# Rescheduled lead-in pieces, fast V projection extended to head group 1, and a tail epilogue that uses the spare xnT columns as scratch

A Trainium2 kernel in Tile, reviewed for correctness before it was run.

## The reference

~~~python
import numpy as np
import jax
import jax.numpy as jnp
def _softmax(x, axis=-1):
    return jax.nn.softmax(x, axis=axis)
def _gelu(x):
    return jax.nn.gelu(x, approximate=True)
def _silu(x):
    return jax.nn.silu(x)
def _sigmoid(x):
    return jax.nn.sigmoid(x)
def _layernorm(x, axis=-1, eps=1e-05):
    m = jnp.mean(x, axis=axis, keepdims=True)
    v = jnp.var(x, axis=axis, keepdims=True)
    return (x - m) / jnp.sqrt(v + eps)
def _scatter_add(tgt, idx, src, axis=0):
    return tgt.at[idx].add(src)
def _segment_sum(src, seg, n):
    return jax.ops.segment_sum(src, seg, n)
kernel_name = 'mk_prb_d1_jaxref_r8_60bc6a'
def setup_inputs(seed: int=0):
    np.random.seed(seed)
    _w = jnp.asarray
    def _L0_attn_setup():
        import jax, jax.numpy as jnp
        import numpy as np
        H = 16
        D = 128
        key = jax.random.key(seed)
        k1, k2, k3 = jax.random.split(key, 3)
        B, S, dim = (2, 256, 256)
        x = jax.random.normal(k1, (B, S, dim), dtype=jnp.float32)
        Wqkv = jax.random.normal(k2, ((H + 2 * H) * D, dim), dtype=jnp.float32) * 0.02
        Wout = jax.random.normal(k3, (dim, H * D), dtype=jnp.float32) * 0.02
        return {'x': x, 'Wqkv': Wqkv, 'Wout': Wout}
    _L0_attn_in = _L0_attn_setup()
    def _L0_ffn_setup():
        import jax, jax.numpy as jnp
        import numpy as np
        EPS = 1e-08
        def _quantize(w):
            gamma = jnp.mean(jnp.abs(w))
            return jnp.clip(jnp.round(w / (gamma + EPS)), -1.0, 1.0)
        def _bitlinear(x, w):
            return jnp.matmul(x, _quantize(w).T)
        key = jax.random.key(seed)
        k1, k2, k3, k4 = jax.random.split(key, 4)
        d, h = (256, 704)
        x = jax.random.normal(k1, (4, 256, d), dtype=jnp.float32)
        w1 = jax.random.normal(k2, (h, d), dtype=jnp.float32)
        w2 = jax.random.normal(k3, (h, d), dtype=jnp.float32)
        w3 = jax.random.normal(k4, (d, h), dtype=jnp.float32)
        return {'x': x, 'w1': w1, 'w2': w2, 'w3': w3}
    _L0_ffn_in = _L0_ffn_setup()
    _d = {'L0_attn_x': _L0_attn_in['x'], 'L0_attn_Wqkv': _L0_attn_in['Wqkv'], 'L0_attn_Wout': _L0_attn_in['Wout'], 'L0_ffn_w1': _L0_ffn_in['w1'], 'L0_ffn_w2': _L0_ffn_in['w2'], 'L0_ffn_w3': _L0_ffn_in['w3']}
    _x0 = _d['L0_attn_x']
    _d['L0_attn_x'] = jax.random.normal(jax.random.fold_in(jax.random.key(seed), 1), (1, 2048, 256), dtype=_x0.dtype)
    del _x0
    return _d
def reference(L0_attn_x, L0_attn_Wqkv, L0_attn_Wout, L0_ffn_w1, L0_ffn_w2, L0_ffn_w3):
    def _L0_attn_ref(x, Wqkv, Wout):
        import jax, jax.numpy as jnp
        import numpy as np
        H = 16
        D = 128
        B, S, _ = x.shape
        qkv = jnp.einsum('bsd,ed->bse', x, Wqkv)
        qkv = qkv.reshape(B, S, 3 * H, D)
        q = qkv[:, :, :H]
        k = qkv[:, :, H:2 * H]
        v = qkv[:, :, 2 * H:]
        logits = jnp.einsum('bqhd,bkhd->bhqk', q, k) * D ** (-0.5)
        w = jax.nn.softmax(logits.astype(jnp.float32), axis=-1).astype(logits.dtype)
        out = jnp.einsum('bhqk,bkhd->bqhd', w, v).reshape(B, S, H * D)
        return jnp.einsum('bse,de->bsd', out, Wout)
    def _L0_ffn_ref(x, w1, w2, w3):
        import jax, jax.numpy as jnp
        import numpy as np
        EPS = 1e-08
        def _quantize(w):
            gamma = jnp.mean(jnp.abs(w))
            return jnp.clip(jnp.round(w / (gamma + EPS)), -1.0, 1.0)
        def _bitlinear(x, w):
            return jnp.matmul(x, _quantize(w).T)
        x1 = _bitlinear(x, w1)
        x2 = _bitlinear(x, w2)
        hidden = jax.nn.sigmoid(x1) * x2
        return _bitlinear(hidden, w3)
    x = L0_attn_x
    xn = _layernorm(x, axis=-1)
    x = x + _L0_attn_ref(xn, L0_attn_Wqkv, L0_attn_Wout) + _L0_ffn_ref(xn, L0_ffn_w1, L0_ffn_w2, L0_ffn_w3)
    return x
_drawn_inputs = setup_inputs
def setup_inputs(seed=0):
    import zlib
    import numpy as np
    out = dict(_drawn_inputs(seed))
    spreads = {}
    factors = {'L0_attn_Wqkv': 8.0, 'L0_attn_Wout': 8.0}
    for name, (base, spread) in spreads.items():
        noise = np.random.default_rng([zlib.crc32(name.encode()), seed]).standard_normal(out[name].shape)
        drawn = base * np.exp(spread * noise) if base else spread * noise
        out[name] = jnp.asarray(drawn.astype(out[name].dtype))
    for name, factor in factors.items():
        out[name] = (out[name] * factor).astype(out[name].dtype)
    return out
~~~

## The kernel before

This version passed the check below.

~~~python
from contextlib import ExitStack
import concourse.bass as bass
import concourse.tile as tile
from concourse import mybir
from concourse.masks import make_identity
from concourse._compat import with_exitstack
F32 = mybir.dt.float32
F32R = mybir.dt.float32r
AF = mybir.ActivationFunctionType
ALU = mybir.AluOpType
AX = mybir.AxisListType
LN_EPS = 1e-05
Q_EPS = 1e-08
@with_exitstack
def layernorm_attention_bitffn_kernel(
    ctx: ExitStack,
    tc: tile.TileContext,
    x: bass.AP,
    wqkvT: bass.AP,
    woutT: bass.AP,
    w1T: bass.AP,
    w2T: bass.AP,
    w3T: bass.AP,
    out: bass.AP,
):
    nc = tc.nc
    P = 128
    S, DM = x.shape
    FF = w1T.shape[1]
    D = P
    HD = woutT.shape[0]
    H = HD // D
    KC = DM // P
    QB = 512
    NB = S // QB
    TB = QB // P
    NKT = S // P
    KQ = NKT // TB
    HALF = S // 2
    FC = -(-FF // P)
    G = 2
    SCALE = D ** -0.5
    LEAD = TB + 2
    const = ctx.enter_context(tc.tile_pool(name="const", bufs=1))
    wpool = ctx.enter_context(tc.tile_pool(name="wpool", bufs=1))
    kvpool = ctx.enter_context(tc.tile_pool(name="kvpool", bufs=2))
    small = ctx.enter_context(tc.tile_pool(name="small", bufs=4))
    ps_s = ctx.enter_context(tc.tile_pool(name="ps_s", bufs=3, space=bass.MemoryType.PSUM))
    ps_av = ctx.enter_context(tc.tile_pool(name="ps_av", bufs=1, space=bass.MemoryType.PSUM))
    ps_m = ctx.enter_context(tc.tile_pool(name="ps_m", bufs=1, space=bass.MemoryType.PSUM))
    ident = const.tile([P, P], F32, tag="ident", name="ident")
    make_identity(nc, ident)
    xnT = const.tile([P, KC, S], F32, tag="xnT", name="xnT")
    weights = {}
    lead_in = True
    def load_weights(g: int, what: str, queue=nc.sync):
        if what == "o":
            w = wpool.tile([P, G, DM], F32, tag="wvo", name=f"wo{g}")
            src = woutT[g * G * D : (g + 1) * G * D, :].rearrange("(h p) e -> p h e", p=P)
        else:
            tag = "wvo" if what == "v" else f"w{what}"
            w = wpool.tile([P, KC, G * D], F32, tag=tag, name=f"w{what}{g}")
            lo = "qkv".index(what) * HD + g * G * D
            src = wqkvT[:, lo : lo + G * D].rearrange("(c p) e -> p c e", p=P)
        queue.dma_start(w, src)
        weights[g, what] = w
    banks = []
    def bank(shape, name: str):
        pool, tag = ((ps_m, "m"), (ps_av, "av"))[len(banks) % 2] if lead_in else (ps_m, "m")
        banks.append(name)
        return pool.tile(shape, F32, tag=tag, name=name)
    kTs, qTs, vs = {}, {}, {}
    xnT_k = xnT.rearrange("p d (k j r) -> p d j k r", j=P // 32, r=32)
    def k_piece(h: int, c: int):
        if c == 0:
            kTs[h] = kvpool.tile([P, S], F32, tag="kT", name=f"kT{h}")
        w = weights[h // G, "k"]
        pm = bank([P, QB], f"pk{h}_{c}")
        for d in range(KC):
            nc.tensor.matmul(
                pm, w[:, d, bass.ts(h % G, D)], xnT_k[:, d, c],
                start=(d == 0), stop=(d == KC - 1),
            )
        nc.scalar.copy(kTs[h][:, bass.ts(c, QB)], pm)
    def q_piece(h: int, c: int):
        w = weights[h // G, "q"]
        pm = bank([P, QB], f"pq{h}_{c}")
        for d in range(KC):
            nc.tensor.matmul(
                pm, w[:, d, bass.ts(h % G, D)], xnT[:, d, bass.ts(c, QB)],
                start=(d == 0), stop=(d == KC - 1),
            )
        qT = kvpool.tile([P, QB], F32, tag="qT", name=f"qT{h}_{c}", bufs=NB + 2)
        nc.scalar.activation(qT, pm, AF.Copy, scale=SCALE)
        qTs[h, c] = qT
    ws, ts = {}, {}
    def weight_sums(h: int):
        wk, wq = (weights[h // G, i][:, :, bass.ts(h % G, D)] for i in "kq")
        w = wpool.tile([P, 4, D], F32, tag="ws", name=f"ws{h}")
        add, sub = ALU.add, ALU.subtract
        nc.gpsimd.tensor_tensor(w[:, 0], wq[:, 0], wq[:, 1], add)
        nc.gpsimd.tensor_tensor(w[:, 1], w[:, 0], wk[:, 0], sub)
        nc.gpsimd.tensor_tensor(w[:, 2], wk[:, 0], wq[:, 0], sub)
        nc.gpsimd.tensor_tensor(w[:, 3], wk[:, 1], w[:, 1], sub)
        ws[h] = w
    def x_sums(c: int):
        t = apool.tile([P, 4, QB], F32, tag=f"t{c}", name=f"t{c}", bufs=1)
        x00, x10 = (xnT[:, d, bass.ts(c, QB)] for d in range(KC))
        x01, x11 = (xnT[:, d, bass.ts(c + 1, QB)] for d in range(KC))
        for i, (a, b) in enumerate(((x01, x00), (x11, t[:, 0]), (x11, x01), (x10, t[:, 1]))):
            nc.gpsimd.tensor_tensor(t[:, i], a, b, ALU.subtract)
        ts[c] = t
    def fast_product(h: int, b: int, i: int, second: bool):
        c = b // 2 * 2
        wk, wq = (weights[h // G, i][:, :, bass.ts(h % G, D)] for i in "kq")
        w, t = ws[h], ts[c]
        x00, x10 = (xnT[:, d, bass.ts(c, QB)] for d in range(KC))
        x11 = xnT[:, 1, bass.ts(c + 1, QB)]
        lhs, rhs = {
            (0, 0): ((wk[:, 0], x00), (w[:, 1], t[:, 1])),
            (0, 1): ((w[:, 2], t[:, 2]), (wq[:, 1], t[:, 3])),
            (1, 0): ((w[:, 0], t[:, 0]), (w[:, 3], x11)),
            (1, 1): ((wk[:, 1], x10),),
        }[b % 2, i][second]
        pm = ps_m.tile([P, QB], F32, tag="m", name=f"pw{h}_{b}_{i}_{int(second)}")
        nc.tensor.matmul(pm, lhs, rhs, start=True, stop=True)
        return pm
    def fast_read(h: int, b: int, i: int, second: bool, pm):
        c = b // 2 * 2
        if (b % 2, i) == (0, 0):
            if not second:
                if c == 0:
                    kTs[h] = kvpool.tile([P, S], F32, tag="kT", name=f"kT{h}")
                for j in range(2):
                    qTs[h, c + j] = kvpool.tile(
                        [P, QB], F32, tag="qT", name=f"qT{h}_{c + j}", bufs=NB + 2
                    )
        k0, k1 = (
            kTs[h].rearrange("p (j k r) -> p k j r", j=P // 32, r=32)[:, j * TB : (j + 1) * TB]
            for j in (c, c + 1)
        )
        q0, q1 = qTs[h, c], qTs[h, c + 1]
        pk = pm.rearrange("p (k j r) -> p k j r", j=P // 32, r=32)
        def q_sum(q, base):
            nc.vector.scalar_tensor_tensor(q, pm, SCALE, base, ALU.mult, ALU.add)
        def k_sum(k, base):
            nc.vector.tensor_tensor(k, pk, base, ALU.add)
        if (b % 2, i) == (0, 0):
            if not second:
                nc.vector.tensor_copy(k0, pk)
            else:
                k_sum(k1, k0)
        elif (b % 2, i) == (0, 1):
            if not second:
                q_sum(q1, q0)
            else:
                q_sum(q0, q1)
        elif (b % 2, i) == (1, 0):
            if not second:
                q_sum(q1, q1)
            k_sum(k1, k1)
        else:
            k_sum(k0, k0)
    def fast_scaled(h: int, b: int):
        c = b // 2 * 2
        k1 = kTs[h].rearrange("p (j k r) -> p k j r", j=P // 32, r=32)[:, (c + 1) * TB : (c + 2) * TB]
        q0 = qTs[h, c].rearrange("p (k j r) -> p k j r", j=P // 32, r=32)
        nc.vector.tensor_scalar(q0, k1, SCALE, None, ALU.mult)
    NV = NKT // 2
    osums = const.tile([P, 2, DM // P, QB], F32, tag="osums", name="osums")
    o3 = const.tile([P, 3, QB], F32, tag="o3", name="o3")
    rinvs = [
        [const.tile([P, 32], F32, tag=f"r{i}{j}", name=f"r{i}{j}") for j in range(2)]
        for i in range(2)
    ]
    def v_piece(g: int, i: int):
        w = weights[g, "v"]
        pm = bank([P, 2, G * D], f"pv{g}_{i}")
        for j in range(2):
            for d in range(KC):
                nc.tensor.matmul(
                    pm[:, j, :], xnT[:, d, bass.ts(2 * i + j, P)], w[:, d, :],
                    start=(d == 0), stop=(d == KC - 1),
                )
        for j in range(G):
            nc.scalar.copy(v_tile(g * G + j)[:, 2 * i : 2 * i + 2], pm[:, :, bass.ts(j, D)])
    def v_tile(h: int):
        if h == 1:
            return osums.rearrange("p b e (k d) -> p (b e k) d", d=D)
        if h not in vs:
            vs[h] = kvpool.tile([P, NKT, D], F32, tag="v", name=f"v{h}", bufs=3)
        return vs[h]
    def v_sums(g: int):
        wv = weights[g, "v"]
        sums_of(wv[:, :, D:], wv[:, :, :D], f"wvs{g}")
    def sums_of(k, q, name: str):
        w = wpool.tile([P, 4, D], F32, tag="wx", name=name)
        nc.gpsimd.tensor_tensor(w[:, 0], q[:, 0], q[:, 1], ALU.add)
        nc.gpsimd.tensor_tensor(w[:, 1], w[:, 0], k[:, 0], ALU.subtract)
        nc.gpsimd.tensor_tensor(w[:, 2], k[:, 0], q[:, 0], ALU.subtract)
        nc.gpsimd.tensor_tensor(w[:, 3], k[:, 1], w[:, 1], ALU.subtract)
        wxs[name] = w
    def fast_v_product(g: int, m: int, second: bool):
        half, m = divmod(m, NB)
        wv, w, t = weights[g, "v"], wxs[f"wvs{g}"], ts[2 * half]
        x00, x10 = (xnT[:, d, bass.ts(2 * half, QB)] for d in range(KC))
        x11 = xnT[:, 1, bass.ts(2 * half + 1, QB)]
        lhs, rhs = (
            ((wv[:, 0, D:], x00), (w[:, 1], t[:, 1])),
            ((w[:, 2], t[:, 2]), (wv[:, 1, :D], t[:, 3])),
            ((w[:, 0], t[:, 0]), (w[:, 3], x11)),
            ((wv[:, 1, D:], x10),),
        )[m][second]
        pm = ps_m.tile([P, QB], F32, tag="m", name=f"pvw{g}_{half}_{m}_{int(second)}")
        nc.tensor.matmul(pm, lhs, rhs, start=True, stop=True)
        return pm
    def v_half(h: int, half: int):
        return v_tile(h)[:, half * NKT // 2 : (half + 1) * NKT // 2]
    def fast_v_read(g: int, m: int, second: bool, pm):
        half, m = divmod(m, NB)
        q, k = (
            v_half(g * G + i, half).rearrange("p k d -> p (k d)").rearrange(
                "p (j k r) -> p k j r", j=P // 32, r=32
            )
            for i in range(G)
        )
        k0, k1, q0, q1 = k[:, :TB], k[:, TB:], q[:, :TB], q[:, TB:]
        pm = pm.rearrange("p (k j r) -> p k j r", j=P // 32, r=32)
        if (m, second) == (0, False):
            nc.vector.tensor_copy(k0, pm)
            return
        todo = {
            (0, True): ((k1, k0),), (1, False): ((q1, k1),), (1, True): ((q0, q1),),
            (2, False): ((q1, q1), (k1, k1)), (2, True): ((k1, k1),), (3, False): ((k0, k0),),
        }[m, second]
        for o, i in todo:
            nc.vector.tensor_tensor(o, pm, i, ALU.add)
    def v_exchanged(h: int, half: int):
        v = v_half(h, half).rearrange("p k d -> p (k d)")
        for j in range(P // 32):
            for q in range(P // 32):
                nc.gpsimd.dma_start(
                    v_part[q // 2][bass.ts(j, 32), bass.ts(q % 2, S // 8)],
                    v[bass.ts(q, 32), bass.ts(j, S // 8)],
                )
    def v_transposed(h: int, half: int):
        v = v_half(h, half).rearrange("p k (q r) -> p q k r", r=32)
        for u in range(2):
            nc.vector.transpose(
                v[:, 2 * u : 2 * u + 2], v_part[u].rearrange("p (q k r) -> p q k r", q=2, r=32)
            )
    wxs, v_part = {}, [xnT[:, 0, bass.ts(c, QB)] for c in (1, 3)]
    ppool = ctx.enter_context(tc.tile_pool(name="ppool", bufs=2))
    front = ExitStack()
    fw = front.enter_context(tc.tile_pool(name="ffw", bufs=1))
    ys = [fw.tile([P, TB, DM], F32, tag=f"y{c}", name=f"y{c}") for c in range(NB)]
    away = ctx.enter_context(tc.tile_pool(name="away", bufs=1, space=bass.MemoryType.DRAM))
    yds = [away.tile([P, DM // P, QB], F32, tag=f"yd{c}", name=f"yd{c}") for c in range(NB)]
    ods = [
        [away.tile([P, QB], F32, tag=f"od{h}_{c}", name=f"od{h}_{c}") for c in range(NB)]
        for h in range(2 * G)
    ]
    rds = [away.tile([TB, P], F32, tag=f"rd{i}", name=f"rd{i}") for i in range(2)]
    def loads(fraw):
        def load_x(c: int, lo: int, hi: int, queue):
            queue.dma_start(
                ys[c][:, lo:hi],
                x[c * QB + lo * P : c * QB + hi * P, :].rearrange("(t p) d -> p t d", p=P),
            )
        load_x(0, 0, 1, nc.sync)
        load_x(0, 1, 2, nc.scalar)
        load_weights(0, "v")
        load_x(0, 2, TB, nc.scalar)
        load_x(1, 0, 2, nc.sync)
        load_x(1, 2, TB, nc.scalar)
        load_weights(0, "q")
        load_x(2, 0, TB, nc.sync)
        load_x(3, 0, TB, nc.sync)
        raw = []
        for i, src in enumerate((w1T, w2T)):
            w = fraw.tile([P, KC, FF], F32, tag=f"w{i}", name=f"w{i}s")
            nc.sync.dma_start(w, src.rearrange("(c p) f -> p c f", p=P))
            raw.append(w)
        w = fraw.tile([P, FC, DM], F32, tag="w2", name="w2s")
        whole = FF // P
        rest = FF - whole * P
        if rest:
            nc.gpsimd.memset(w[:LAST, whole, :], 0.0)
        nc.sync.dma_start(
            w[:, :whole, :], w3T[: whole * P, :].rearrange("(c p) e -> p c e", p=P)
        )
        if rest:
            nc.sync.dma_start(w[LAST:, whole, :], w3T[whole * P :, :])
        raw.append(w)
        load_weights(0, "k")
        return raw
    xns = {}
    def normalized(fraw, c: int, t0: int = 0, t1: int = TB):
        y = ys[c]
        m = t1 - t0
        mv = fraw.tile([P, m, 2], F32, tag=f"mv{m}", name=f"mv{c}_{t0}", bufs=2)
        for t in range(t0, t1):
            st = fraw.tile([P, 6], F32, tag="st", name=f"st{c}_{t}", bufs=4)
            nc.vector.bn_stats(st, y[:, t, :])
            nc.vector.bn_aggr(mv[:, t - t0, :], st)
        ve = fraw.tile([P, m], F32, tag=f"ve{m}", name=f"ve{c}_{t0}", bufs=2)
        nc.vector.tensor_scalar(ve, mv[:, :, 1], LN_EPS, None, ALU.add)
        sd = fraw.tile([P, m], F32, tag=f"sd{m}", name=f"sd{c}_{t0}", bufs=2)
        nc.scalar.activation(sd, ve, AF.Sqrt)
        r0 = fraw.tile([P, m], F32, tag=f"r0{m}", name=f"r0{c}_{t0}", bufs=2)
        nc.vector.reciprocal(r0, sd)
        e0 = fraw.tile([P, m], F32, tag=f"e0{m}", name=f"e0{c}_{t0}", bufs=2)
        nc.vector.scalar_tensor_tensor(e0, ve, -0.5, r0, ALU.mult, ALU.mult)
        nc.vector.tensor_tensor(e0, e0, r0, ALU.mult)
        rstd = fraw.tile([P, m], F32, tag=f"rstd{m}", name=f"rstd{c}_{t0}", bufs=2)
        nc.vector.scalar_tensor_tensor(rstd, e0, 1.5, r0, ALU.add, ALU.mult)
        if t0 == 0:
            xns[c] = fraw.tile([P, TB, DM], F32, tag="xn", name=f"xn{c}")
        for t in range(t0, t1):
            nc.vector.tensor_scalar(
                xns[c][:, t, :], y[:, t, :], mv[:, t - t0, 0:1], rstd[:, t - t0 : t - t0 + 1],
                ALU.subtract, ALU.mult,
            )
    def turned(c: int, t0: int = 0, t1: int = TB):
        pt = ps_s.tile([P, KC, QB], F32, tag="s", name=f"pxn{c}_{t0}")
        for d in range(KC):
            for t in range(t0, t1):
                nc.tensor.transpose(
                    pt[:, d, bass.ts(t - t0, P)], xns[c][:, t, bass.ts(d, P)], ident
                )
        m = (t1 - t0) * P
        nc.scalar.copy(xnT[:, :, c * QB + t0 * P : c * QB + t0 * P + m], pt[:, :, :m])
    LAST = P - FF % P
    ones = fw.tile([P, P], F32, tag="ones", name="ones")
    quantized, pgs, asums = {}, [], []
    def magnitude(fraw, i: int, w):
        wf = w.rearrange("p c f -> p (c f)")
        scratch = fraw.tile([P, FC * DM], mybir.dt.bfloat16, tag="abs", name=f"abs{i}")
        asum = fraw.tile([P, 1], F32, tag=f"asum{i}", name=f"asum{i}")
        nc.scalar.activation(scratch[:, : wf.shape[1]], wf, AF.Abs, accum_out=asum)
        asums.append(asum)
    def magnitude_of_all(i: int):
        if i == 0:
            pgs.append(ps_s.tile([P, 2, QB], F32, tag="s", name="pg"))
        nc.tensor.matmul(pgs[0][:, 0, i : i + 1], ones, asums[i], start=True, stop=True)
    def quantize(fraw, i: int, w):
        wf = w.rearrange("p c f -> p (c f)")
        pos = fraw.tile([P, 1], F32, tag=f"pos{i}", name=f"pos{i}")
        neg = fraw.tile([P, 1], F32, tag=f"neg{i}", name=f"neg{i}")
        nc.vector.tensor_scalar(
            pos, pgs[0][:, 0, i : i + 1], 0.5 / (FF * DM), 0.5 * Q_EPS, ALU.mult, ALU.add
        )
        nc.vector.tensor_scalar(neg, pos, -1.0, None, ALU.mult)
        low = fraw.tile([P, FC * DM], F32, tag="low", name=f"low{i}")
        lo = low[:, : wf.shape[1]]
        nc.vector.tensor_scalar(lo, wf, neg, None, ALU.is_lt)
        lo = lo.rearrange("p (c f) -> p c f", c=w.shape[1])
        if i == 0:
            quantized["last"] = fw.tile([P, KC, P], F32R, tag="wlast", name="wlast")
        whole = FF // P * P if i < 2 else w.shape[2]
        wq = fw.tile([P, w.shape[1], whole], F32R, tag=f"w{i}q", name=f"w{i}q")
        parts = [(wq, 0, whole)]
        if i < 2:
            parts.append((quantized["last"][:, :, i * LAST : (i + 1) * LAST], whole, FF))
        for o, f0, f1 in parts:
            nc.vector.scalar_tensor_tensor(
                o, w[:, :, f0:f1], pos, lo[:, :, f0:f1], ALU.is_gt, ALU.subtract
            )
        quantized[i] = wq
    xs, hids, yTs = {}, {}, {}
    assert 2 * (FF % P) == P
    def halved(high, low, full):
        nc.scalar.copy(high, full)
        nc.vector.tensor_tensor(low, full, high, ALU.subtract)
    def halved_x(c: int):
        xs[c] = [
            fw.tile([P, KC, QB], F32R, tag=f"x{i}", name=f"x{i}{c}", bufs=2) for i in "hl"
        ]
        halved(xs[c][0], xs[c][1], xnT[:, :, bass.ts(c, QB)])
    def hidden(fp, c: int, f: int):
        ph = ps_s.tile([P, 2, QB], F32, tag="s", name=f"ph{c}_{f}")
        todo = [(d, i) for i in (1, 0) for d in range(KC)]
        if f == FC - 1:
            ws = [quantized["last"]]
        else:
            ws = [quantized[j][:, :, bass.ts(f, P)] for j in range(2)]
        for j, w in enumerate(ws):
            for d, i in todo:
                nc.tensor.matmul(
                    ph[:, j, :], w[:, d], xs[c][i][:, d],
                    start=((d, i) == todo[0]), stop=((d, i) == todo[-1]),
                )
        p0 = LAST if f == FC - 1 else 0
        sg = fp.tile([P, QB], F32, tag="sg", name=f"sg{c}_{f}", bufs=2)
        nc.scalar.activation(sg[p0:], ph[: P - p0, 0, :], AF.Sigmoid)
        nc.vector.tensor_tensor(sg[p0:], sg[p0:], ph[p0:, len(ws) - 1, :], ALU.mult)
        hid = [fp.tile([P, QB], F32R, tag=f"hid{i}", name=f"hid{i}{c}_{f}", bufs=4) for i in "hl"]
        halved(hid[0][p0:], hid[1][p0:], sg[p0:])
        hids[c, f] = hid
    def summed(fp, c: int, f: int):
        p0 = LAST if f == FC - 1 else 0
        if f == 0:
            yTs[c] = [
                (ps_m, ps_av)[e].tile([P, QB], F32, tag=("m", "av")[e], name=f"pf{c}_{e}")
                for e in range(DM // P)
            ]
        hid = hids.pop((c, f))
        for e in range(DM // P):
            for i in (1, 0):
                nc.tensor.matmul(
                    yTs[c][e], quantized[2][p0:, f, bass.ts(e, P)], hid[i][p0:],
                    start=(f == 0 and i == 1), stop=(f == FC - 1 and i == 0),
                )
        if f == FC - 1:
            yT = fp.tile([P, DM // P, QB], F32, tag="yT", name=f"yT{c}", bufs=1)
            for e in range(DM // P):
                nc.scalar.copy(
                    yT[:, e].rearrange("p (j t r) -> p t j r", t=TB, r=32),
                    yTs[c][e].rearrange("p (t j r) -> p t j r", t=TB, r=32),
                )
            nc.sync.dma_start(yds[c], yT)
    with tc.manual_schedule():
        nc.gpsimd.memset(ones, 1.0)
        for i in range(2):
            nc.gpsimd.memset(rinvs[i][0], 0.0)
        idle = ps_s.tile([P, 2, QB], F32, tag="s", name="idle")
        for i in range(20):
            nc.tensor.transpose(idle[:, i % 2, :P], ident, ident)
        with tc.tile_pool(name="fraw", bufs=1) as fraw:
            raw = loads(fraw)
            normalized(fraw, 0, 0, 2)
            turned(0, 0, 2)
            normalized(fraw, 0, 2, TB)
            v_piece(0, 0)
            turned(0, 2, TB)
            normalized(fraw, 1)
            q_piece(0, 0)
            v_piece(0, 1)
            turned(1, 0, 2)
            turned(1, 2, TB)
            normalized(fraw, 2)
            magnitude(fraw, 0, raw[0])
            v_piece(0, 2)
            q_piece(0, 1)
            magnitude_of_all(0)
            v_piece(0, 3)
            turned(2, 0, 2)
            turned(2, 2, TB)
            normalized(fraw, 3)
            quantize(fraw, 0, raw[0])
            magnitude(fraw, 1, raw[1])
            v_piece(0, 4)
            q_piece(0, 2)
            magnitude_of_all(1)
            turned(3)
            quantize(fraw, 1, raw[1])
            magnitude(fraw, 2, raw[2])
            v_piece(0, 5)
            v_piece(0, 6)
            q_piece(0, 3)
            magnitude_of_all(2)
            halved_x(0)
            quantize(fraw, len(raw) - 1, raw[-1])
        for c in range(2):
            k_piece(0, c)
        fp = front.enter_context(tc.tile_pool(name="ffn", bufs=2))
        chunks = [(c, f) for c in range(NB) for f in range(FC)]
        for i, (c, f) in enumerate(chunks):
            hidden(fp, c, f)
            if f == 2 and c + 1 < NB:
                halved_x(c + 1)
            if i < 2:
                k_piece(0, i + 2)
            else:
                summed(fp, *chunks[i - 2])
        warm = small.tile([P, 1], F32, tag="warm", name="warm", bufs=1)
        nc.scalar.activation(warm, ident[:, 0:1], AF.Exp)
    NQ = P // 32
    SP_DMAS = 10
    blocks = [(h, b) for h in range(H) for b in range(NB)]
    sums, exps, parts, pTs, avs, rbs = {}, {}, {}, {}, {}, {}
    def scores(v: int, late=None):
        n, t = divmod(v, TB)
        h, b = blocks[n]
        halves, ps = [], []
        mx = small.tile([P, 2], F32, tag="mx", name=f"mx{v}")
        for i in range(2):
            s = ps_s.tile([P, HALF], F32, tag="s", name=f"s{v}_{i}")
            for j in range(HALF // QB):
                nc.tensor.matmul(
                    s[:, bass.ts(j, QB)], qTs[h, b][:, bass.ts(t, P)],
                    kTs[h][:, i * HALF + j * QB : i * HALF + (j + 1) * QB],
                    start=True, stop=True,
                )
            nc.vector.tensor_reduce(mx[:, i : i + 1], s, AX.X, ALU.max)
            halves.append(s)
        nm = small.tile([P, 1], F32, tag="nm", name=f"nm{v}")
        nc.vector.tensor_reduce(nm, mx, AX.X, ALU.max, negate=True)
        if t == 0:
            sums[n] = small.tile([P, TB, 2], F32, tag="sum", name=f"sum{n}")
        if late:
            late()
        for i, s in enumerate(halves):
            p = ppool.tile([P, HALF], F32, tag="p", name=f"p{v}_{i}", bufs=4)
            nc.scalar.activation(
                p, s, AF.Exp, bias=nm, accum_out=sums[n][:, t, i : i + 1],
            )
            ps.append(p)
        exps[v] = ps
    def exchanged(v: int):
        ps = exps.pop(v)
        parts[v] = [
            ppool.tile([P, 2, S // NQ], F32, tag=f"part{i}", name=f"part{v}_{i}") for i in range(2)
        ]
        todo = [(j + 2 * a, g + 2 * i) for a in range(2) for i in range(2) for j in range(2) for g in range(2)]
        for m, (j, g) in enumerate(todo):
            (nc.sync if m < SP_DMAS else nc.scalar).dma_start(
                parts[v][g // 2][bass.ts(j, 32), g % 2, :],
                ps[j // 2][bass.ts(g, 32), bass.ts(j % 2, S // NQ)],
            )
    def inverses(n: int):
        ri, riT = rinvs[n % 2]
        nc.vector.tensor_tensor(ri[:, :TB], sums[n][:, :, 0], sums[n][:, :, 1], ALU.add)
        nc.vector.reciprocal(ri[:, :TB], ri[:, :TB])
        nc.vector.transpose(riT, ri)
        for j in range(P // 32):
            nc.gpsimd.dma_start(
                rds[n % 2][:, bass.ts(j, 32)], riT[32 * j : 32 * j + TB, :]
            )
    def spread(n: int):
        rb = oT
        if n >= NBK - NB:
            rb = kvpool.tile([P, QB], F32, tag="qT", name=f"rb{n}", bufs=NB + 2)
        nc.gpsimd.dma_start(rb, rds[n % 2].rearrange("t p -> (t p)").partition_broadcast(P))
        rbs[n] = rb
    def transposed(v: int):
        n, t = divmod(v, TB)
        if t == 0:
            pTs[n] = apool.tile([P, TB, NQ, S // NQ], F32, tag="pT", name=f"pT{n}")
        for i, part in enumerate(parts.pop(v)):
            nc.vector.transpose(pTs[n][:, t, 2 * i : 2 * i + 2], part)
    def weighted(n: int, k: int, part=None):
        h, b = blocks[n]
        t0, t1 = (0, TB) if part is None else (part * TB // 2, (part + 1) * TB // 2)
        if k == 0:
            pool, tag = (ps_s, "s") if part == 0 else (ps_av, "av")
            avs[n] = pool.tile([P, QB], F32, tag=tag, name=f"av{n}_{t0}")
        av = avs[n][:, : (t1 - t0) * P]
        nc.tensor.matmul(
            av, v_tile(h)[:, k, :],
            pTs[n][:, t0:t1].rearrange("p t g (k q) -> p (t g) k q", q=32)[:, :, k, :],
            start=(k == 0), stop=(k == NKT - 1),
        )
        if k == NKT - 1:
            m = 1 if part == 1 else t1 - t0
            for t in range(t0, t1, m):
                o, rb = (a[:, t * P : (t + m) * P] for a in (oT, rbs[n]))
                nc.vector.tensor_tensor(o, av[:, (t - t0) * P : (t - t0 + m) * P], rb, ALU.mult)
    def put_away(n: int):
        h, b = blocks[n]
        nc.gpsimd.dma_start(ods[h % (2 * G)][b], oT)
    def o_fetched(g: int, pair: int, i: int, head: int, c: int):
        nc.gpsimd.dma_start(o3[:, i], ods[(g * G + head) % (2 * G)][2 * pair + c])
    def y_moved(pair: int, c: int, back: bool):
        y, yd = osums[:, c], yds[2 * pair + c]
        nc.gpsimd.dma_start(*((yd, y) if back else (y, yd)))
    def o_difference(i: int, a: int, b: int):
        nc.gpsimd.tensor_tensor(o3[:, i], o3[:, a], o3[:, b], ALU.subtract)
    def o_moved(g: int, i: int, t: int):
        pair, more = i // 2, i == 1
        at = i % 2, t
        if at == (0, 0):
            o_difference(1, 2, 1)
            y_moved(pair, 0, False)
        elif at == (0, 1):
            o_difference(0, 1, 0)
        elif at == (0, 2):
            o_fetched(g, pair, 2, 1, 0)
        elif at == (1, 0):
            o_difference(2, 2, 1)
            if more:
                o_fetched(g, 1, 0, 0, 0)
        elif at == (1, 1):
            y_moved(pair, 1, True)
        elif at == (1, 2):
            if more:
                y_moved(1, 1, False)
                o_fetched(g, 1, 1, 0, 1)
            else:
                y_moved(pair, 0, True)
        elif at == (1, 3) and more:
            y_moved(pair, 0, True)
            o_fetched(g, 1, 2, 1, 1)
            o_difference(1, 1, 0)
    def o_begun(g: int, i: int, t: int):
        at = i, t
        if at == (6, 2):
            o_fetched(g, 0, 0, 0, 0)
        elif at == (6, 3):
            o_fetched(g, 0, 1, 0, 1)
        elif at == (7, 1):
            o_difference(1, 1, 0)
        elif at == (7, 2):
            o_fetched(g, 0, 2, 1, 1)
        if at == ((6, 3) if g else (7, 3)):
            y_moved(0, 1, False)
    def o_parts(g: int, m: int):
        w = weights[g, "o"]
        k, q = w[:, :, :P], w[:, :, P:]
        s = wxs[f"wos{g}"]
        k0, k1, q0, q1 = (0, 0), (1, 0), (0, 1), (1, 1)
        return (
            ((s[:, 0], 1, (k1, q1)), (s[:, 3], 2, (k1,))),
            ((k[:, 0], 0, (k1, q1, k0, q0)),),
            ((s[:, 2], 0, (q0, q1)), (k[:, 1], 2, (k0,))),
            ((s[:, 1], 1, (k1, q0, q1)), (q[:, 1], 2, (q0,))),
        )[m % NB]
    def fast_o_product(g: int, m: int, second: bool):
        lhs, i, _ = o_parts(g, m)[second]
        pm = ps_m.tile([P, QB], F32, tag="m", name=f"pow{g}_{m}_{int(second)}")
        nc.tensor.matmul(pm, lhs, o3[:, i], start=True, stop=True)
        return pm
    def fast_o_read(g: int, m: int, second: bool, pm):
        pm = pm.rearrange("p (t j r) -> p t j r", t=TB, r=32)
        for c, e in o_parts(g, m)[second][2]:
            y = osums[:, c, e].rearrange("p (j t r) -> p t j r", t=TB, r=32)
            nc.vector.tensor_tensor(y, pm, y, ALU.add)
    sofar, pos = {}, {}
    def turning_back(b: int):
        part = osums[:, 0].rearrange("p e q -> p (e q)").rearrange(
            "p (i e q) -> p i e q", i=P // 32, q=P
        )
        for i in range(P // 32):
            for j in range(P // 32):
                nc.gpsimd.dma_start(
                    part[bass.ts(j, 32), i], yds[b][bass.ts(i, 32), :, bass.ts(j, P)]
                )
        if b % 2 == 0:
            tag, bufs = (("kT", 2), ("v", 3))[b // 2]
            y = kvpool.tile([P, S], F32, tag=tag, name=f"ya{b}", bufs=bufs)
            y = y.rearrange("p (b t d) -> p b t d", b=2, d=DM)
            sofar[b], sofar[b + 1] = y[:, 0], y[:, 1]
        nc.gpsimd.dma_start(
            sofar[b], x[b * QB : (b + 1) * QB, :].rearrange("(t p) d -> p t d", p=P)
        )
    def turned_back(b: int):
        yn = osums[:, 1].rearrange("p e q -> p (e q)").rearrange("p (t d) -> p t d", d=DM)
        yv = yn.rearrange("p t (e i s) -> p i e t s", e=DM // P, s=32)
        part = osums[:, 0].rearrange("p e q -> p (e q)").rearrange(
            "p (i e t r) -> p i e t r", i=P // 32, t=TB, r=32
        )
        for i in range(P // 32):
            nc.vector.transpose(yv[:, i], part[:, i])
        nc.gpsimd.tensor_tensor(sofar[b], sofar[b], yn, ALU.add)
    def opened(n: int, u: int, pool=ps_m, tag: str = "m"):
        b = blocks[n][1]
        m = 1 if n == NBK - 1 and u else 2
        pos[n, u] = pms = []
        for j in range(2):
            if j % m == 0:
                pm = pool.tile([P, m, DM], F32, tag=tag, name=f"po{n}_{u}_{j}")
            pms.append(pm[:, j % m, :])
            if m == 1:
                first_head(n, 2 * u + j, pms[j])
    def first_head(n: int, t: int, pm):
        b = blocks[n][1]
        nc.tensor.matmul(
            pm, o3[:, b % 2, bass.ts(t, P)], weights[H // G - 1, "o"][:, 0, :],
            start=True, stop=False,
        )
    def projected(n: int, u: int, pool=ps_m, tag: str = "m"):
        b = blocks[n][1]
        if (n, u) not in pos:
            opened(n, u, pool, tag)
        pms = pos.pop((n, u))
        for j in range(2):
            t = 2 * u + j
            if not (n == NBK - 1 and u):
                first_head(n, t, pms[j])
            nc.tensor.matmul(
                pms[j], oT[:, bass.ts(t, P)], weights[H // G - 1, "o"][:, 1, :],
                start=False, stop=True,
            )
        y = sofar[b]
        for j in range(2):
            t = 2 * u + j
            nc.vector.tensor_tensor(y[:, t, :], pms[j], y[:, t, :], ALU.add)
            if j or n == NBK - 1:
                t0 = t if n == NBK - 1 else t - 1
                (nc.scalar if n == NBK - 1 and j else nc.sync).dma_start(
                    out[b * QB + t0 * P : b * QB + (t + 1) * P, :].rearrange(
                        "(t p) d -> p t d", p=P
                    ),
                    y[:, t0 : t + 1, :],
                )
    NBK = len(blocks)
    GB = G * NB
    first = {
        1: [("v", 0, NV - 1), ("k", 1, 0)], 2: [("k", 1, 1), ("k", 1, 2)],
        3: [("k", 1, 3), ("q", 1, 0)], 4: [("q", 1, 1), ("v", 1, 0)], 5: [("v", 1, 1), ("v", 1, 2)],
    }
    made = {p for todo in first.values() for p in todo}
    def between(n: int, t: int):
        g, i = divmod(n, GB)
        last = NBK - NB
        how = {
            (5, 0): (v_exchanged, 0, 0), (5, 2): (v_transposed, 0, 0), (6, 1): (v_transposed, 1, 0),
            (7, 0): (v_exchanged, 0, 1), (7, 2): (v_transposed, 0, 1),
        }.get((i, t))
        if t == 0:
            if 0 < n <= last:
                put_away(n - 1)
        if t == 1:
            spread(n)
            if i == NB - 1 and g and g + 1 < H // G:
                load_weights(g + 1, "v", nc.gpsimd)
            elif i == GB - 1 and n < last or n == last - 1:
                load_weights(g, "o", nc.gpsimd)
        if g and i < NB:
            o_moved(g - 1, i, t)
        elif n < last:
            o_begun(g, i, t)
        if how and g and g + 1 < H // G:
            how[0]((g + 1) * G + how[1], how[2])
        if g > 1 and (i, t) == (0, 1):
            v_transposed(g * G + 1, 1)
        if t == 2:
            if i == GB - 1 and n < last:
                wo = weights[g, "o"]
                sums_of(wo[:, :, :P], wo[:, :, P:], f"wos{g}")
            if g and i in (5, 7) and g + 1 < H // G:
                v_exchanged((g + 1) * G + 1, i // 2 - 2)
            if n >= last - 1:
                b = n + 1 - last
                nc.gpsimd.dma_start(o3[:, b % 2], ods[(H - 2) % (2 * G)][b])
        if t == 3:
            if i == NB - 1 and g and g + 1 < H // G:
                v_sums(g + 1)
            elif n == NBK - 2:
                spread(NBK - 1)
        b, odd = divmod(n * TB + t - (last * TB - 1), 2)
        if not odd and 0 <= b <= NB:
            if b:
                turned_back(b - 1)
            if b < NB:
                turning_back(b)
    with tc.manual_schedule():
        for u in range(-LEAD, (NBK - 1) * TB):
            n, t = divmod(u, TB)
            v = u + LEAD
            lead_in = u < 0
            more = v < NBK * TB
            h, b = blocks[v // TB] if more else (H, 0)
            seven = 2 <= h + 1 < H and v % TB < 2
            hi = h + 1, b, v % TB
            product, read, twice = fast_product, fast_read, (b % 2, v % TB) != (1, 1)
            g, i = divmod(n, GB)
            if n >= GB and t < 2:
                i, j = divmod(i, NB)
                j = 2 * j + t
                if not i:
                    seven, hi = True, (g - 1, j)
                    product, read, twice = fast_o_product, fast_o_read, j % NB != 1
                elif g + 1 < H // G:
                    seven, hi = True, (g + 1, j)
                    product, read, twice = fast_v_product, fast_v_read, j % NB != NB - 1
            pms = []
            def beside():
                if v == 0:
                    for c, f in chunks[-2:]:
                        summed(fp, c, f)
                if seven:
                    pms.append(product(*hi, False))
                    read(*hi, False, pms[0])
            if more:
                scores(v, late=beside)
            if lead_in:
                for what, hg, i in first.get(v, ()):
                    {"q": q_piece, "k": k_piece, "v": v_piece}[what](hg, i)
                if v == 1:
                    front.close()
                    apool = ctx.enter_context(tc.tile_pool(name="apool", bufs=2))
                    oT = apool.tile([P, QB], F32, tag="oT", name="oT", bufs=1)
                    load_weights(1, "v")
                    for c in range(0, NB, 2):
                        x_sums(c)
            elif t == 0:
                if n < GB and ("v", 1, n) not in made:
                    v_piece(1, n)
            elif t == 1 and n > NBK - NB:
                projected(n - 1, 0)
            if h == 0:
                if v % TB == 0 and ("k", 1, b) not in made:
                    k_piece(1, b)
                elif v % TB == 1 and ("q", 1, b) not in made:
                    q_piece(1, b)
            if b == NB - 1 and h + 2 < H:
                if h % G == 0 and v % TB in (0, 2):
                    load_weights(h // G + 1, "qk"[v % TB // 2], nc.gpsimd)
                if v % TB == 3:
                    weight_sums(h + 2)
            first_of_pair = product is fast_product and (b % 2, v % TB) == (0, 0)
            twice = seven and twice
            ahead = KQ // 2 if first_of_pair else KQ - 1
            if u >= 0:
                for k in range(t * KQ, t * KQ + ahead):
                    weighted(n, k)
            if twice:
                pms.append(product(*hi, True))
            if t == 2 and -1 <= n < NBK - 1:
                inverses(n + 1)
            if v > 1 and v - 2 < NBK * TB - 1:
                transposed(v - 2)
            if twice:
                read(*hi, True, pms[1])
            if seven and first_of_pair:
                fast_scaled(h + 1, b)
            if more and t != TB - 1:
                exchanged(v)
            if u >= 0:
                for k in range(t * KQ + ahead, (t + 1) * KQ):
                    weighted(n, k)
            if more and t == TB - 1:
                exchanged(v)
            if v == NBK * TB + 1:
                transposed(v - 2)
            if t == 1 and n > NBK - NB:
                projected(n - 1, 1)
            if u >= 0:
                between(n, t)
        n = NBK - 1
        for k in range(NKT):
            weighted(n, k, 0)
            if k in (KQ - 1, 3 * KQ - 1):
                projected(n - 1, k // (2 * KQ), ps_s, "s")
        for k in range(NKT):
            weighted(n, k, 1)
            if k == KQ - 1:
                projected(n, 0, ps_m, "m")
                opened(n, 1, ps_s, "s")
        projected(n, 1, ps_s, "s")
def kernel(**inputs):
    import numpy as _np
    import concourse.bacc as _bacc
    import concourse.tile as _tile
    from concourse import mybir as _mybir
    from concourse.bass_utils import run_bass_kernel_spmd as _run
    x = _np.asarray(inputs["L0_attn_x"])
    laid = {
        "x": x.reshape(x.shape[1:]),
        "wqkvT": _np.asarray(inputs["L0_attn_Wqkv"]).T,
        "woutT": _np.asarray(inputs["L0_attn_Wout"]).T,
        "w1T": _np.asarray(inputs["L0_ffn_w1"]).T,
        "w2T": _np.asarray(inputs["L0_ffn_w2"]).T,
        "w3T": _np.asarray(inputs["L0_ffn_w3"]).T,
    }
    nc = _bacc.Bacc("TRN2", target_bir_lowering=False, num_devices=1)
    arrays, args = {}, []
    for name, a in laid.items():
        a = _np.ascontiguousarray(a)
        arrays[f"in_{name}_dram"] = a
        args.append(
            nc.dram_tensor(
                f"in_{name}_dram", a.shape, _mybir.dt.from_np(a.dtype), kind="ExternalInput"
            ).ap()
        )
    args.append(
        nc.dram_tensor(
            "out_0_dram", laid["x"].shape, _mybir.dt.from_np(x.dtype), kind="ExternalOutput"
        ).ap()
    )
    with _tile.TileContext(nc) as tc:
        layernorm_attention_bitffn_kernel(tc, *args)
    r = _run(nc, [arrays], core_ids=[0])
    return r.results[0]["out_0_dram"].reshape(x.shape)
~~~

## The change

The change shortens the front by moving two projection pieces (`v_piece(0, 6)` and `q_piece(0, 3)`) into the lead-in. It also replaces the plain V projection of heads 2 and 3 with the seven-product form that the later head groups already use. In the tail, the accumulated output is turned back to token rows through `v_part`, the two columns of `xnT` that are dead by then, instead of `osums`. That lets the work start six steps earlier and spreads it at four steps per block. The second half of each `projected` within the loop moves one step later, and the early output stores go to the gpsimd queue.

~~~diff
--- before.py
+++ after.py
@@ -455,10 +455,8 @@
             turned(3)
             quantize(fraw, 1, raw[1])
             magnitude(fraw, 2, raw[2])
             v_piece(0, 5)
-            v_piece(0, 6)
-            q_piece(0, 3)
             magnitude_of_all(2)
             halved_x(0)
             quantize(fraw, len(raw) - 1, raw[-1])
         for c in range(2):
@@ -626,33 +624,39 @@
             y = osums[:, c, e].rearrange("p (j t r) -> p t j r", t=TB, r=32)
             nc.vector.tensor_tensor(y, pm, y, ALU.add)
     sofar, pos = {}, {}
     def turning_back(b: int):
-        part = osums[:, 0].rearrange("p e q -> p (e q)").rearrange(
-            "p (i e q) -> p i e q", i=P // 32, q=P
-        )
         for i in range(P // 32):
+            part = v_part[i // 2][:, bass.ts(i % 2, DM)].rearrange("p (e q) -> p e q", q=P)
             for j in range(P // 32):
                 nc.gpsimd.dma_start(
-                    part[bass.ts(j, 32), i], yds[b][bass.ts(i, 32), :, bass.ts(j, P)]
+                    part[bass.ts(j, 32)], yds[b][bass.ts(i, 32), :, bass.ts(j, P)]
                 )
+    def turned_back(b: int):
         if b % 2 == 0:
-            tag, bufs = (("kT", 2), ("v", 3))[b // 2]
+            tag, bufs = (("v", 3), ("kT", 2))[b // 2]
             y = kvpool.tile([P, S], F32, tag=tag, name=f"ya{b}", bufs=bufs)
             y = y.rearrange("p (b t d) -> p b t d", b=2, d=DM)
             sofar[b], sofar[b + 1] = y[:, 0], y[:, 1]
-        nc.gpsimd.dma_start(
-            sofar[b], x[b * QB : (b + 1) * QB, :].rearrange("(t p) d -> p t d", p=P)
-        )
-    def turned_back(b: int):
-        yn = osums[:, 1].rearrange("p e q -> p (e q)").rearrange("p (t d) -> p t d", d=DM)
-        yv = yn.rearrange("p t (e i s) -> p i e t s", e=DM // P, s=32)
-        part = osums[:, 0].rearrange("p e q -> p (e q)").rearrange(
-            "p (i e t r) -> p i e t r", i=P // 32, t=TB, r=32
-        )
+        yv = sofar[b].rearrange("p t (e i s) -> p i e t s", e=DM // P, s=32)
         for i in range(P // 32):
-            nc.vector.transpose(yv[:, i], part[:, i])
-        nc.gpsimd.tensor_tensor(sofar[b], sofar[b], yn, ALU.add)
+            part = v_part[i // 2][:, bass.ts(i % 2, DM)]
+            nc.vector.transpose(
+                yv[:, i], part.rearrange("p (e t r) -> p e t r", t=TB, r=32)
+            )
+        for u in range(2):
+            nc.gpsimd.dma_start(
+                v_part[u].rearrange("p (t d) -> p t d", d=DM),
+                x[b * QB + 2 * u * P : b * QB + 2 * (u + 1) * P, :].rearrange(
+                    "(t p) d -> p t d", p=P
+                ),
+            )
+    def x_added(b: int):
+        for u in range(2):
+            y = sofar[b][:, 2 * u : 2 * u + 2]
+            nc.gpsimd.tensor_tensor(
+                y, v_part[u].rearrange("p (t d) -> p t d", d=DM), y, ALU.add
+            )
     def opened(n: int, u: int, pool=ps_m, tag: str = "m"):
         b = blocks[n][1]
         m = 1 if n == NBK - 1 and u else 2
         pos[n, u] = pms = []
@@ -686,19 +690,21 @@
             t = 2 * u + j
             nc.vector.tensor_tensor(y[:, t, :], pms[j], y[:, t, :], ALU.add)
             if j or n == NBK - 1:
                 t0 = t if n == NBK - 1 else t - 1
-                (nc.scalar if n == NBK - 1 and j else nc.sync).dma_start(
+                queue = nc.scalar if n == NBK - 1 and j else nc.sync
+                (queue if n > NBK - 3 else nc.gpsimd).dma_start(
                     out[b * QB + t0 * P : b * QB + (t + 1) * P, :].rearrange(
                         "(t p) d -> p t d", p=P
                     ),
                     y[:, t0 : t + 1, :],
                 )
     NBK = len(blocks)
     GB = G * NB
     first = {
-        1: [("v", 0, NV - 1), ("k", 1, 0)], 2: [("k", 1, 1), ("k", 1, 2)],
-        3: [("k", 1, 3), ("q", 1, 0)], 4: [("q", 1, 1), ("v", 1, 0)], 5: [("v", 1, 1), ("v", 1, 2)],
+        1: [("v", 0, NV - 1), ("k", 1, 0)], 2: [("k", 1, 1), ("q", 0, NB - 1)],
+        3: [("k", 1, 2), ("q", 1, 0)], 4: [("k", 1, 3), ("q", 1, 1)],
+        5: [("q", 1, 2), ("v", 0, NV - 2)],
     }
     made = {p for todo in first.values() for p in todo}
     def between(n: int, t: int):
         g, i = divmod(n, GB)
@@ -711,40 +717,41 @@
             if 0 < n <= last:
                 put_away(n - 1)
         if t == 1:
             spread(n)
-            if i == NB - 1 and g and g + 1 < H // G:
+            if i == NB - 1 and g + 1 < H // G:
                 load_weights(g + 1, "v", nc.gpsimd)
             elif i == GB - 1 and n < last or n == last - 1:
                 load_weights(g, "o", nc.gpsimd)
         if g and i < NB:
             o_moved(g - 1, i, t)
         elif n < last:
             o_begun(g, i, t)
-        if how and g and g + 1 < H // G:
+        if how and g + 1 < H // G:
             how[0]((g + 1) * G + how[1], how[2])
-        if g > 1 and (i, t) == (0, 1):
+        if g and (i, t) == (0, 1):
             v_transposed(g * G + 1, 1)
         if t == 2:
             if i == GB - 1 and n < last:
                 wo = weights[g, "o"]
                 sums_of(wo[:, :, :P], wo[:, :, P:], f"wos{g}")
-            if g and i in (5, 7) and g + 1 < H // G:
+            if i in (5, 7) and g + 1 < H // G:
                 v_exchanged((g + 1) * G + 1, i // 2 - 2)
             if n >= last - 1:
                 b = n + 1 - last
                 nc.gpsimd.dma_start(o3[:, b % 2], ods[(H - 2) % (2 * G)][b])
         if t == 3:
-            if i == NB - 1 and g and g + 1 < H // G:
+            if i == NB - 1 and g + 1 < H // G:
                 v_sums(g + 1)
             elif n == NBK - 2:
                 spread(NBK - 1)
-        b, odd = divmod(n * TB + t - (last * TB - 1), 2)
-        if not odd and 0 <= b <= NB:
-            if b:
-                turned_back(b - 1)
-            if b < NB:
-                turning_back(b)
+        b, r = divmod(n * TB + t - ((last - 2) * TB + 1), TB)
+        if r == 0 and 0 < b <= NB:
+            x_added(b - 1)
+        if r == 0 and 0 <= b < NB:
+            turning_back(b)
+        if r == 2 and 0 <= b < NB:
+            turned_back(b)
     with tc.manual_schedule():
         for u in range(-LEAD, (NBK - 1) * TB):
             n, t = divmod(u, TB)
             v = u + LEAD
@@ -754,9 +761,9 @@
             seven = 2 <= h + 1 < H and v % TB < 2
             hi = h + 1, b, v % TB
             product, read, twice = fast_product, fast_read, (b % 2, v % TB) != (1, 1)
             g, i = divmod(n, GB)
-            if n >= GB and t < 2:
+            if n >= NB and t < 2:
                 i, j = divmod(i, NB)
                 j = 2 * j + t
                 if not i:
                     seven, hi = True, (g - 1, j)
@@ -780,14 +787,10 @@
                 if v == 1:
                     front.close()
                     apool = ctx.enter_context(tc.tile_pool(name="apool", bufs=2))
                     oT = apool.tile([P, QB], F32, tag="oT", name="oT", bufs=1)
-                    load_weights(1, "v")
                     for c in range(0, NB, 2):
                         x_sums(c)
-            elif t == 0:
-                if n < GB and ("v", 1, n) not in made:
-                    v_piece(1, n)
             elif t == 1 and n > NBK - NB:
                 projected(n - 1, 0)
             if h == 0:
                 if v % TB == 0 and ("k", 1, b) not in made:
@@ -823,9 +826,9 @@
             if more and t == TB - 1:
                 exchanged(v)
             if v == NBK * TB + 1:
                 transposed(v - 2)
-            if t == 1 and n > NBK - NB:
+            if t == 2 and n > NBK - NB:
                 projected(n - 1, 1)
             if u >= 0:
                 between(n, t)
         n = NBK - 1
~~~

## The check

The check is the build for the chip, then a run in the instruction-level simulator with its race detector on. The run must end, and the outputs must be finite and agree with the reference within bounds. The ways it can end:

A. it passes
B. a data race: two accesses to the same memory (SBUF, PSUM or DRAM) that nothing orders, a PSUM bank conflict among them
C. a semaphore race: a wait that different increments can meet, or an increment or clear that is not ordered with a wait and can change what the wait sees
D. deadlock or hang: instructions wait on each other for ever, whether the build finds the cycle, the simulator stops, or the run times out
E. NaN or inf turns up in an output or on the way
F. wrong values: finite, but they differ from the reference by more than the check allows
G. a read of memory that was never written or still holds another tile's data, or an access out of bounds
H. the build refuses the kernel: no space, an operand or instruction that the hardware rules do not allow, or a check of the builder such as low-precision accumulation
I. the chip stops the program with an error

## The review, before the run

Constants: NB = TB = KQ = 4, NKT = 16, NV = 8, G = 2, LEAD = 6, NBK = 64, `last` = 60. Step u is block n, phase t, and scores run at v = u + 6.

**Coverage of pieces.** V of group 0 has pieces 0–5 in the front, 7 at v=1 and 6 at v=5. `weighted(0, 12..15)` needs the last two at u=3. Head 0's fourth Q is made at v=2 and used from v=12. Head 1 has K 0–3 at v=1–4 and Q 0–2 at v=3–5; Q 3 still comes from the `h == 0` branch at v=13. Nothing is missing or made twice.

**`qT`, six slots.** `q1_2` at v=5 is the seventh tile. `q0_0` was last read by `scores(3)`, so a slot is free. The `bank()` parity at v=1 is unchanged, because 13 earlier banks replace 15.

**V of group 1.** `load_weights(1, "v")` now comes at (3,1), after the last `wvo` reader at v=5. `v_sums(1)` is at (3,3) and the first product at n=4. Products j = 0..7 fall at n=4..7, t<2. `load_weights(0, "o")` at (7,1) and `sums_of` at (7,2) both follow the last product, which has no second half (j=7). The K/Q products fall at t=2,3, so the single `ps_m` bank is not contended.

**Exchange through `v_part`.** `v_exchanged(2,0)` at (5,0) follows j=2, which completes q0 and q1. Head 3's half 0 completes at j=3 (5,1) and is exchanged at (5,2), after `v_transposed(2,0)` in the same call. The chain ends with `v_transposed(3,1)` at (8,1), now enabled by `if g and (i, t) == (0, 1)`; `weighted` first needs that half at n=12. Head 2 is complete at (7,2), before n=8.

**Early overwrite of `xnT[:, 0]` chunks 1 and 3.** First write is at n=5. Plain readers end with `q_piece(1, 3)` at u=7, and `x_sums` ran at v=1. The fast products read only x00, x10, x11 and `ts`.

**`v`, three slots.** At n=4 only v0 occupies one. At n=12 only v3 is live. At n=58 v14 and v15 are live, so `ya0` takes v13's slot, last read at n=55.

**`kT`, two slots.** `ya2` is first written at u=243. kT14 was last read by `scores(239)` at u=233.

**Tail timing.** `turning_back(b)` is at n=58+b, t=1; `turned_back(b)` at t=3; `x_added(b)` at n=59+b, t=1. Final writes of `yds` are: [1] at (57,1), [0] at (57,3), [3] at (59,1), [2] at (59,2). Reads come at (58,1), (59,1), (60,1) and (61,1), all later. `x_added(3)` lands at (62,1), within the loop. `projected` needs `sofar[0]` at (61,1), `sofar[1]` at (62,1), and the rest after the loop.

**Scratch order.** `v_part` cycles through exchange DMA, vector transpose, x DMA, gpsimd add, next exchange DMA, in program order on one tracked tile. v_transposed(15,1) at (56,1) is its last earlier user.

**Shapes.** The sixteen blocks [32, 2, 128] cover both `v_part` tiles. `yv[:, i]` and `part` are both [128, 2, 4, 32], with the same strides as before, and they fill all of `sofar[b]`. The x rows `2 * u * P` match `sofar[b][:, 2 * u : 2 * u + 2]`.

**Least trusted: `projected(n - 1, 1)` moved to t=2.** It reads `o3[:, b % 2]` and `oT`. `between(61, 2)` refills `o3[:, 0]`, the row that `projected(60, 1)` reads, but `projected` is written before `between`. The same holds for `o3[:, 1]` at n=62. `oT` is next written by `weighted(n, 15)` at t=3, and `spread` uses a `qT` tile for n ≥ 60.

**Waits.** Every new wait points to earlier code, and no new slot waits on a later reader. The load of `wq1` at v=12, ahead of `q_piece(1, 3)`, is unchanged.

**Engine rules.** gpsimd touches only SBUF here, and the DMAs moved to its queue are plain fp32 copies.

**Numerics.** Group 1 uses the same fp32 scheme as the later groups, and the final sum has the same terms.

A 88%, B 2%, C 1%, D 3%, E 1%, F 3%, G 1%, H 1%, I 0%

Forecast: A

## The result

The version passed the check. It also gave the right result on a Trainium2 chip.

## Why

No partial runs or earlier tries are shown, so the order of accesses below is read from the code. The pass agrees with it.

**`v_part` used eight blocks earlier.** `v_part` is the 512-token chunks 1 and 3 of `xnT[:, 0]`. The first new write is `v_exchanged(2, 0)` at block 5, phase 0, which is u=20.

The old code was still running `v_piece(1, n)` there, and those matmuls read `xnT[:, d, bass.ts(2 * i + j, P)]`. The change removes them. The last plain reader left is `q_piece(1, 3)` at v=13, u=7. The fast products read only `x00`, `x10`, `x11` and `ts`.

Had one plain `v_piece(1, n)` with tokens in chunk 1 or 3 stayed behind u=20, it would have projected exchange data: finite and wrong (not run).

**The `wvo` slot.** This tag has one slot. `v_piece(0, 6)` now reads `wv0` at v=5, and the load of `wv1` has moved to `load_weights(g + 1, "v", nc.gpsimd)` at block 3, phase 1, u=13. `v_sums(1)` follows at (3,3) and the first product at u=16.

Leaving the old `load_weights(1, "v")` at v=1 would probably have deadlocked (not run):
- In code order the sync-queue load (v=1) comes first, and the reader that holds the slot, `v_piece(0, 6)` (v=5), comes later.
- The load would wait for that reader. `exchanged(1)` sits behind the load on the sync queue, and `transposed(1)` on the vector engine waits for it at v=3.
- The row maxima of `scores(4)` come after that on the vector engine. Without them, the three `ps_s` slots run out and TensorE cannot get past `scores(5)` to `v_piece(0, 6)`.

**The V exchange chain.** Head 2's first half is complete after product j=2 at (5,0) and head 3's after j=3 at (5,1). Inside `between(5, 2)`, `how[0](...)` runs `v_transposed(2, 0)` before `v_exchanged(3, 0)` refills the same scratch.

The last link depends on `if g and (i, t) == (0, 1)`. With the old `g > 1`, the second half of head 3 would have stayed untransposed, giving wrong V values in blocks 12 to 15 (not run).

**The tail.** `turning_back(b)` falls at block 58+b, phase 1. The final `yds` writes are [1] at (57,1), [0] at (57,3), [3] at (59,1) and [2] at (59,2). The reads are at (58,1), (59,1), (60,1) and (61,1).

The margin is thinnest for b=0: write at (57,3), read at (58,1), two steps. For b=2 it is three: write at (59,2), read at (60,1). A schedule one block earlier would have read `yds[0]` at (57,1) and `yds[2]` at (59,1), each before its last `y_moved` (not run).

For each b the scratch passes from exchange DMA to vector transpose, to x DMA, to the gpsimd add in the next block. `x_added(b - 1)` is written before `turning_back(b)` in the same call, so the next exchange waits for the add. Swapped, the add would take exchange data for x (not run).

**Reused slots.** `ya0` takes the slot of head 13's V, last read in block 55, and is first written at (58,3). `ya2` takes `kT14`'s slot, last read by `scores(239)` at u=233, and is first written at u=243.

**The second half of `projected`.** It is now at t=2 and reads `o3[:, b % 2]`. The refill of that row is in `between(n, 2)`, written later in the same trip, so the DMA waits for the matmuls. `oT` is next written at phase 3, and from block 60 `spread` uses a `qT` tile.

**Numerics.** Heads 2 and 3 use the same fp32 sums as the later head groups. The result stayed within the check's bounds.

**Not settled.** The error margin is not shown, nor is whether the dependency tracker orders accesses by byte range or by whole tile. By reading, either would keep the code's order on the bytes of the scratch.

## On a chip

The version also gave the right result on a Trainium2 chip, so what stays open is rare timing that those runs may not have met. The Trainium skill page "DMA: Bandwidth & Descriptors" says that sharing a queue does not order one DMA's writes before a later DMA that reads them, so the reads of `yds` in `turning_back`, after the writes by `y_moved`, rest on generated completion waits. How many chip runs were made is not shown.

## The review in hindsight

The forecast was right. The deciding step was "Early overwrite of `xnT[:, 0]` chunks 1 and 3", which found the last plain reader at u=7 against the first scratch write at u=20. The table of `yds` writes and reads then closed the tail.

One choice was weak. The review gave least trust to `projected(n - 1, 1)`, although two lines in one trip fix that order: `projected` is written before `between`. The moved `wvo` load deserved more, since `v_piece(0, 6)` now reads the single slot at v=5. The review placed the new load correctly but did not work out that the old position at v=1 would have waited for later code.

"At n=4 only v0 occupies one" is loose: v0's last read is at block 3, so by n=4 it is no longer live and its slot can be released. The conclusion about three slots stands.

## What to carry to other kernels

When a buffer is borrowed as scratch earlier than before, list every remaining reader of its old contents, and check that each now stands ahead of the first scratch write or was removed.
When a reader is moved later, check the next tile of its tag: if the tag has no other free slot, a load written before that reader waits for code that comes after it, and a shared queue can turn that wait into a cycle.
When a special case such as `g > 1` is widened, check that every stage of the chain is widened together: load, sums, products, exchange and last transpose.
